# A change to a kernel

A Trainium2 kernel in raw Bass. Each change is traced through the code before it is run; then its result is given, and at the end why.

## The inputs

From the reference program:

~~~python
kernel_name = 'mk_dlrm_tower_d1_rec_r8_7b6c91'
~~~

The reference program's inputs, by name, type and shape:

~~~text
r_dense_features: float32 [512, 128]
ids: int32 [512, 26]
tbl_0: float32 [1250, 128]
tbl_1: float32 [125000, 128]
tbl_2: float32 [1000, 128]
tbl_3: float32 [12500, 128]
tbl_4: float32 [1250, 128]
tbl_5: float32 [1000, 128]
tbl_6: float32 [1250, 128]
tbl_7: float32 [12500, 128]
tbl_8: float32 [1000, 128]
tbl_9: float32 [1250, 128]
tbl_10: float32 [12500, 128]
tbl_11: float32 [12500, 128]
tbl_12: float32 [1250, 128]
tbl_13: float32 [1000, 128]
tbl_14: float32 [1000, 128]
tbl_15: float32 [1250, 128]
tbl_16: float32 [1000, 128]
tbl_17: float32 [1000, 128]
tbl_18: float32 [12500, 128]
tbl_19: float32 [1000, 128]
tbl_20: float32 [12500, 128]
tbl_21: float32 [12500, 128]
tbl_22: float32 [1250, 128]
tbl_23: float32 [12500, 128]
tbl_24: float32 [1250, 128]
tbl_25: float32 [1250, 128]
W_top1: float32 [607, 512]
b_top1: float32 [512]
W_top2: float32 [512, 256]
b_top2: float32 [256]
W_top3: float32 [256, 1]
~~~

## The kernel

This version passes the check below. Lines that stand in the diff are not repeated here, as marked.

~~~python
import numpy as np
import concourse.bass as bass
from concourse import mybir
from contextlib import ExitStack
BATCH, FIELDS, DIM = 512, 26, 128
# ... lines 6 to 33 stand in the diff
PAIR_TILES = 3
PAIR_ROWS = DIAGS * FEATS // PAIR_TILES
def pair_row_order():
    row_of = {}
    row = DIM + FIELDS
    for f in range(FIELDS):
        row_of[(f, FIELDS)] = DIM + f
# ... lines 41 to 47 stand in the diff
               w3, out):
    fp32 = mybir.dt.float32
    fp32r = mybir.dt.float32r
    i32 = mybir.dt.int32
    ALU = mybir.AluOpType
    ACT = mybir.ActivationFunctionType
    J1, J2 = HID1 // 128, HID2 // 128
    H1, H2 = J1 // 2, J2 // 2
    ctx = ExitStack()
    with ctx:
        def sb(name, shape, dt=fp32):
            return ctx.enter_context(nc.sbuf_tensor(name, shape, dt))
        def pb(name, shape):
# ... lines 61 to 80 stand in the diff
        resident = sb("resident", [128, RESIDENT, BATCH])
        feats = sb("feats", [128, GROUPS, QUAD, SLOTS])
        gram = sb("gram", [128, GROUPS, FEATS])
        gram_by_sample = sb("gram_by_sample", [128, FEATS + DIAGS, SLOTS])
        pairs = sb("pairs", [128, DIAGS, FEATS])
        pairs_t = sb("pairs_t", [PAIR_ROWS, PAIR_TILES, TILE])
        h1_t = sb("h1_t", [128, J1, TILE])
        h2_t = sb("h2_t", [128, J2, TILE])
# ... lines 89 to 95 stand in the diff
        b2_sb = sb("b2_sb", [128, J2])
        ones = sb("ones", [128, 128])
        ident = sb("ident", [128, 128])
        feats_ps = [pb(f"feats_ps{i}", [128, PER_BANK, TILE]) for i in range(2)]
# ... lines 100 to 114 stand in the diff
        table_high_split = sem("table_high_split")
        table_low_split = sem("table_low_split")
        dve_one_hot_set = sem("dve_one_hot_set")
        act_one_hot_set = sem("act_one_hot_set")
        distance_set = sem("distance_set")
        looked_up = sem("looked_up")
        lookup_copied = sem("lookup_copied")
        dense_loaded = sem("dense_loaded")
        weights_loaded = sem("weights_loaded")
        ones_set = sem("ones_set")
        ident_set = sem("ident_set")
        padding_set = sem("padding_set")
# ... lines 127 to 133 stand in the diff
        resident_placed = sem("resident_placed")
        chunk_computed = sem("chunk_computed")
        act_diag_copied = sem("act_diag_copied")
        dve_diag_copied = sem("dve_diag_copied")
        gram_turned = sem("gram_turned")
        act_pairs_packed = sem("act_pairs_packed")
        dve_pairs_packed = sem("dve_pairs_packed")
        pairs_turned = sem("pairs_turned")
        act_pairs_copied = sem("act_pairs_copied")
        dve_pairs_copied = sem("dve_pairs_copied")
        h1_computed = sem("h1_computed")
        act_h1_rectified = sem("act_h1_rectified")
        dve_h1_rectified = sem("dve_h1_rectified")
        h2_computed = sem("h2_computed")
        act_h2_rectified = sem("act_h2_rectified")
        dve_h2_rectified = sem("dve_h2_rectified")
        y_computed = sem("y_computed")
        y_copied = sem("y_copied")
        out_written = sem("out_written")
# ... lines 153 to 160 stand in the diff
        def by_slot(first, count):
            return feats[:, :, :, first:first + count].rearrange("p i s n -> p n (i s)")
        def copy_bank(engine_copy, bank):
            n = len(slots_of(bank))
            return engine_copy(by_slot(bank * PER_BANK, n), bank_ps[bank][:, 0:n, :])
        pairs_flat = pairs[:, :, :].rearrange("p k f -> p (k f)")
# ... lines 167 to 172 stand in the diff
            sp.dma_start(ids_sb[:, 0:TILES * GATHERS].rearrange("p (t f) -> p t f", t=TILES),
                         ids_gathered.rearrange("(t p) f -> p t f", p=TILE)).then_inc(ids_loaded, 16)
            def load_table(j):
                rows_first = 112 * LOOKUP_CHUNKS
                sp.dma_start(table[j % TABLE_BUFFERS][0:112, :],
                             lookup_tables[j][0:rows_first, :].rearrange("(p c) d -> p (c d)", c=LOOKUP_CHUNKS)
                             ).then_inc(table_loaded[j % TABLE_BUFFERS], 16)
                sp.dma_start(table[j % TABLE_BUFFERS][112:LOOKUP_PARTS, :],
                             lookup_tables[j][rows_first:, :].rearrange("(p c) d -> p (c d)", c=LOOKUP_CHUNKS)
# ... lines 182 to 190 stand in the diff
            sp.dma_start(w2_sb[:, :, :], w2.rearrange("(j p) n -> p j n", p=128)).then_inc(weights_loaded, 16)
            sp.dma_start(w_dense2_sb[:, :, :], w_dense.rearrange("(c p) n -> p c n", c=2)).then_inc(weights_loaded, 16)
            with nc.allow_non_contiguous_dma(reason="bias and last-layer vectors, one value per partition"):
                sp.dma_start(b1_sb[:, :], b1.rearrange("(j p) -> p j", p=128)).then_inc(weights_loaded, 16)
                sp.dma_start(b2_sb[:, :], b2.rearrange("(j p) -> p j", p=128)).then_inc(weights_loaded, 16)
                sp.dma_start(w3_sb[:, :], w3.rearrange("(j p) o -> p (j o)", p=128)).then_inc(weights_loaded, 16)
            sp.wait_ge(y_copied, TILES)
            sp.dma_start(out, y_row[:, :]).then_inc(out_written, 16)
            sp.wait_ge(out_written, 16)
        @block.gpsimd
        def _(pool):
            nc.gpsimd.iota(row_number_i[:, :], pattern=[[1, LOOKUP_CHUNKS]], base=0,
                           channel_multiplier=LOOKUP_CHUNKS).then_inc(row_number_i_set, 1)
            nc.gpsimd.memset(ones[:, :], 1.0).then_inc(ones_set, 1)
# ... lines 205 to 258 stand in the diff
                    for q in range(CHUNK_GROUPS):
                        i = chunk * CHUNK_GROUPS + q
                        bank, at = q // PER_BANK, q % PER_BANK
                        last = nc.tensor.matmul(
                            gram_ps[chunk % 2][:, bank, at * GRAM_COLS:(at + 1) * GRAM_COLS].rearrange(
                                "p (s g) -> p s g", s=QUAD),
                            feats[:, i, :, :].rearrange("p s f -> p (s f)"),
# ... lines 266 to 281 stand in the diff
                    last = nc.tensor.transpose(pairs_ps[0:PAIR_ROWS, k // 2, (k % 2) * TILE:(k % 2 + 1) * TILE],
# ... lines 283 to 315 stand in the diff
                last = nc.tensor.transpose(pairs_ps[:, 0, t * TILE:(t + 1) * TILE], dense_rows[:, t, :], ident[:, :])
            last.then_inc(dense_transposed, 1)
# ... lines 318 to 331 stand in the diff
                    "p (c q) g -> p c q g", c=2),
                gram_ps[chunk % 2][SLOTS * s:SLOTS * (s + 1), :, 0:PER_BANK * GRAM_COLS].rearrange(
                    "p c (q s g) -> p c q s g", q=PER_BANK, s=QUAD)[:, :, :, s, :])
# ... lines 335 to 408 stand in the diff
            for j in range(LOOKUPS):
                if j + 1 < LOOKUPS:
                    set_one_hot(j + 1)
                if j + 2 < LOOKUPS:
                    split_table_high(j + 2)
# ... lines 414 to 429 stand in the diff
                    nc.vector.tensor_scalar(one_hot[j % 2][c][:, :], lookup_ids[0:LOOKUP_PARTS, j, :],
                                            row_number[0:LOOKUP_PARTS, c:c + 1], None,
# ... lines 432 to 459 stand in the diff
                        last = copy_diagonal(nc.vector.tensor_copy, chunk, s)
                    last.then_inc(dve_diag_copied, 1)
                dve.wait_ge(act_diag_copied, (t + 1) * CHUNKS)
                dve.wait_ge(dve_diag_copied, (t + 1) * CHUNKS)
                nc.vector.transpose(gram_by_sample[:, 0:FEATS, :],
                                    gram[:, :, :].rearrange("p i g -> p g i")).then_inc(gram_turned, 1)
                nc.vector.transpose(gram_by_sample[:, FEATS:FEATS + DIAGS, :],
                                    gram[:, :, 0:DIAGS].rearrange("p i g -> p g i")).then_inc(gram_turned, 1)
# ... lines 468 to 500 stand in the diff
            for j in range(LOOKUPS):
# ... lines 502 to 520 stand in the diff
    ids = np.asarray(inputs["ids"])
    w1 = np.asarray(inputs["W_top1"])
    arrays = {
        "dense": np.ascontiguousarray(inputs["r_dense_features"]),
        "ids_gathered": np.ascontiguousarray(ids[:, GATHERED]),
        "ids_looked_up": np.ascontiguousarray(ids[:, LOOKED_UP].T.reshape(-1)),
        "w_pairs": np.ascontiguousarray(w1[pair_row_order()]),
        "w_dense": np.ascontiguousarray(np.concatenate([w1[:DIM], w1[-DIM:]])),
    }
    tables = [f"tbl_{f}" for f in range(FIELDS)]
    for name in tables + ["b_top1", "W_top2", "b_top2", "W_top3"]:
        arrays[name] = np.ascontiguousarray(inputs[name])
    nc = bacc.Bacc("TRN2", target_bir_lowering=False, num_devices=1)
    ap = {name: nc.dram_tensor("in_" + name, a.shape, mybir.dt.from_np(a.dtype), kind="ExternalInput").ap()
          for name, a in arrays.items()}
    out = nc.dram_tensor("out_y", (BATCH, 1), mybir.dt.float32, kind="ExternalOutput").ap()
    dlrm_tower(nc, ap["dense"], ap["ids_gathered"], ap["ids_looked_up"], [ap[tables[f]] for f in GATHERED],
               [ap[tables[f]] for f in LOOKED_UP], ap["w_pairs"], ap["w_dense"], ap["b_top1"], ap["W_top2"],
               ap["b_top2"], ap["W_top3"], out.rearrange("b o -> o b"))
    r = run_bass_kernel_spmd(nc, [{"in_" + name: a for name, a in arrays.items()}], core_ids=[0])
    return r.results[0]["out_y"]
~~~

## The check

Each version is built for the chip and then run in the instruction-level simulator with its race detector on. The run must end, and the outputs must be finite and agree with the reference within bounds. A version can fail by a data race, a semaphore race, a deadlock, NaN or inf, wrong values, a read of memory that it has not written, or a refusal by the build. The simulator fills memory that was never written with NaN and refuses most reads of bytes that still belong to an earlier tile. The race detector takes semaphore waits and drains, with what follows from them, as order. Queue order serves between TensorE's matmuls and transposes, except in the row-tile case below; on another engine it does not order a compute instruction's write after an earlier compute instruction's read, whatever the distance. It also counts as data races, when nothing orders them, two engines on one PSUM bank and 32-partition quadrant, reads included; two matmuls from different row tiles of one tiling mode into one bank and quadrant; and two Pool instructions in which different Q7 cores both read or both write the same 16 partitions, the cores being counted from each operand's start partition. A wait on an engine's compute instruction covers its earlier compute instructions. Most reads of SBUF or PSUM bytes last written under another tensor's name are refused, padding included.

## Change 1, to the kernel above

~~~diff
--- before.py
+++ after.py
@@ -6,28 +6,33 @@
 HID1, HID2 = 512, 256
 TABLE_ROWS = [1250, 125000, 1000, 12500, 1250, 1000, 1250, 12500, 1000, 1250, 12500, 12500, 1250,
               1000, 1000, 1250, 1000, 1000, 12500, 1000, 12500, 12500, 1250, 12500, 1250, 1250]
-LOOKUPS = 6
+LOOKUPS = 8
 LOOKED_UP = [f for f in range(FIELDS) if TABLE_ROWS[f] == min(TABLE_ROWS)][:LOOKUPS]
 GATHERED = [f for f in range(FIELDS) if f not in LOOKED_UP]
 GATHERS = len(GATHERED)
 LOOKUP_CHUNKS = 8
 LOOKUP_PARTS = min(TABLE_ROWS) // LOOKUP_CHUNKS
 DVE_CHUNKS = 6
+ACT_CHUNKS = LOOKUP_CHUNKS - DVE_CHUNKS
 TILE = 128
 TILES = BATCH // TILE
 QUAD = 4
 GROUPS = TILE // QUAD
 SLOTS = 32
 FEATS = FIELDS + 1
-RESIDENT = LOOKUPS + 1
+RESIDENT = 1 + LOOKUPS
 DIAGS = FEATS // 2
 UNWRAPPED = FEATS - DIAGS
 PER_BANK = 4
 ROW_BANKS = (GATHERS + PER_BANK - 1) // PER_BANK
 DVE_BANKS = [bank for bank in range(ROW_BANKS) if bank % 3 == 2]
 ACT_BANKS = [bank for bank in range(ROW_BANKS) if bank not in DVE_BANKS]
-LATE_BANKS = 4
-TABLE_BUFFERS = 3
+EARLY_BANKS = 2
+LATE_BANKS = 3
+PLACES = 3
+TABLE_BUFFERS = 2
+SPLIT_BUFFERS = 3
+WARM_UP = 9
 GRAM_COLS = QUAD * FEATS
 CHUNKS = 4
 CHUNK_GROUPS = GROUPS // CHUNKS
@@ -41,7 +46,7 @@
         for g in range(f + 1, FIELDS):
             row_of[(f, g)] = row
             row += 1
-    feature = GATHERED + LOOKED_UP + [FIELDS]
+    feature = GATHERED + [FIELDS] + LOOKED_UP
     return np.array([row_of[tuple(sorted((feature[f], feature[(f + k) % FEATS])))]
                      for k in range(1, DIAGS + 1) for f in range(FEATS)])
 def dlrm_tower(nc, dense, ids_gathered, ids_looked_up, gathered_tables, lookup_tables, w_pairs, w_dense, b1, w2, b2,
@@ -61,20 +66,19 @@
             return ctx.enter_context(nc.psum_tensor(name, shape, fp32))
         def sem(name):
             return ctx.enter_context(nc.semaphore(name))
-        ids_sb = sb("ids_sb", [128, (TILES + 1) * GATHERS], i32)
-        tile_ids = sb("tile_ids", [128, GATHERS], i32)
-        rows = sb("rows", [128, GATHERS, DIM])
+        ids_sb = sb("ids_sb", [128, TILES * GATHERS], i32)
+        rows = [sb(f"rows{place}", [128, GATHERS, DIM]) for place in range(PLACES)]
         dense_rows = sb("dense_rows", [128, TILES, DIM])
         lookup_ids = sb("lookup_ids", [128, LOOKUPS, BATCH], i32)
         row_number_i = sb("row_number_i", [128, LOOKUP_CHUNKS], i32)
         row_number = sb("row_number", [128, LOOKUP_CHUNKS])
         minus_row_number = sb("minus_row_number", [128, LOOKUP_CHUNKS])
-        distance = sb("distance", [LOOKUP_PARTS, BATCH])
+        distance = [sb(f"distance{i}", [LOOKUP_PARTS, BATCH]) for i in range(ACT_CHUNKS)]
         table = [sb(f"table{i}", [LOOKUP_PARTS, LOOKUP_CHUNKS * DIM]) for i in range(TABLE_BUFFERS)]
         table_high = [sb(f"table_high{i}", [LOOKUP_PARTS, LOOKUP_CHUNKS * DIM], fp32r)
-                       for i in range(TABLE_BUFFERS)]
+                      for i in range(SPLIT_BUFFERS)]
         table_low = [sb(f"table_low{i}", [LOOKUP_PARTS, LOOKUP_CHUNKS * DIM], fp32r)
-                       for i in range(TABLE_BUFFERS)]
+                      for i in range(SPLIT_BUFFERS)]
         one_hot = [[sb(f"one_hot{i}_{c}", [LOOKUP_PARTS, BATCH], fp32r) for c in range(LOOKUP_CHUNKS)]
                    for i in range(2)]
         dense_si = sb("dense_si", [128, TILES, QUAD, GROUPS])
@@ -89,7 +93,6 @@
         y_row = sb("y_row", [1, BATCH])
         w_pairs_sb = sb("w_pairs_sb", [PAIR_ROWS, PAIR_TILES, HID1])
         w_dense2_sb = sb("w_dense2_sb", [128, 2, HID1])
-        w_dense_sb = sb("w_dense_sb", [128, HID1])
         w2_sb = sb("w2_sb", [128, J1, HID2])
         w3_sb = sb("w3_sb", [128, J2])
         b1_sb = sb("b1_sb", [128, J1])
@@ -100,15 +103,14 @@
         gram_ps = [pb(f"gram_ps{i}", [128, 2, 512]) for i in range(2)]
         pairs_ps = pb("pairs_ps", [128, 2, 512])
         early_gram_ps = [gram_ps[0][:, c, :].rearrange("p (n b) -> p n b", n=PER_BANK) for c in range(2)]
-        bank_ps = [feats_ps[0], feats_ps[1], early_gram_ps[0], early_gram_ps[1], feats_ps[0], feats_ps[1]]
+        bank_ps = [feats_ps[0], feats_ps[1], early_gram_ps[0], early_gram_ps[1], feats_ps[0]]
+        assert ROW_BANKS <= len(bank_ps)
         h1_ps = gram_ps[1][:, :, 0:H1 * TILE].rearrange("p c (j b) -> p c j b", b=TILE)
-        h2_ps = gram_ps[0][:, :, 0:H2 * TILE].rearrange("p c (j b) -> p c j b", b=TILE)
-        y_ps = pairs_ps[0:1, 0, 2 * TILE:3 * TILE]
+        h2_ps = pairs_ps[:, :, 3 * TILE:(3 + H2) * TILE].rearrange("p c (j b) -> p c j b", b=TILE)
+        y_ps = feats_ps[1][0:1, 0, :]
         lookup_ps = [gram_ps[1][:, c, :] for c in range(2)]
         ids_loaded = sem("ids_loaded")
-        ids_staged = sem("ids_staged")
-        first_lookup_ids_loaded = sem("first_lookup_ids_loaded")
-        other_lookup_ids_loaded = sem("other_lookup_ids_loaded")
+        lookup_ids_loaded = [sem(f"lookup_ids_loaded{i}") for i in range(3)]
         table_loaded = [sem(f"table_loaded{i}") for i in range(TABLE_BUFFERS)]
         row_number_i_set = sem("row_number_i_set")
         row_number_set = sem("row_number_set")
@@ -127,7 +129,7 @@
         w_dense_summed = sem("w_dense_summed")
         dense_transposed = sem("dense_transposed")
         dense_copied = sem("dense_copied")
-        gathered = [sem(f"gathered{bank}") for bank in range(ROW_BANKS)]
+        gathered = [[sem(f"gathered{place}_{bank}") for bank in range(ROW_BANKS)] for place in range(PLACES)]
         bank_transposed = sem("bank_transposed")
         act_bank_copied = sem("act_bank_copied")
         dve_bank_copied = sem("dve_bank_copied")
@@ -153,8 +155,6 @@
         WEIGHT_LOADS = 16 * 6
         def slots_of(bank):
             return range(bank * PER_BANK, min((bank + 1) * PER_BANK, GATHERS))
-        EARLY_BANKS = 2
-        EARLY_IDS = EARLY_BANKS * PER_BANK
         dense_si_flat = dense_si[:, :, :, :].rearrange("p t s i -> p (t s i)")
         def tile_columns(t):
             return bass.ds(t * TILE, TILE)
@@ -167,6 +167,9 @@
         def pair_view(first_f, count):
             base = gram_by_sample[:, 1 + first_f, first_f:first_f + 1]
             return bass.AP(base.tensor, base.offset, [list(base.ap[0]), [SLOTS, DIAGS], [SLOTS + 1, count]])
+        def load_lookup_ids(engine, first, end, loaded):
+            engine.dma_start(lookup_ids[:, first:end, :].rearrange("p n b -> p (n b)"),
+                             ids_looked_up[first * BATCH:end * BATCH].partition_broadcast(128)).then_inc(loaded, 16)
         block = ctx.enter_context(nc.Block())
         @block.sync
         def _(sp):
@@ -182,9 +185,11 @@
                              ).then_inc(table_loaded[j % TABLE_BUFFERS], 16)
             load_table(0)
             sp.dma_start(dense_rows[:, :, :], dense.rearrange("(t p) d -> p t d", p=TILE)).then_inc(dense_loaded, 16)
-            for j in range(1, LOOKUPS):
-                if j >= TABLE_BUFFERS:
-                    sp.wait_ge(table_low_split, j - TABLE_BUFFERS + 1)
+            load_lookup_ids(sp, 1, 2, lookup_ids_loaded[1])
+            load_table(1)
+            load_lookup_ids(sp, 2, LOOKUPS, lookup_ids_loaded[2])
+            for j in range(TABLE_BUFFERS, LOOKUPS):
+                sp.wait_ge(table_low_split, j - TABLE_BUFFERS + 1)
                 load_table(j)
             sp.dma_start(w_pairs_sb[:, :, :],
                          w_pairs.rearrange("(t p) n -> p t n", p=PAIR_ROWS)).then_inc(weights_loaded, 16)
@@ -205,54 +210,75 @@
             pool.wait_ge(ones_set, 1)
             nc.gpsimd.affine_select(out=ident[:, :], in_=ones[:, :], compare_op=ALU.is_equal, fill=0.0, base=0,
                                     pattern=[[-1, 128]], channel_multiplier=1).then_inc(ident_set, 1)
-            def gather_tile(t):
+            pool.wait_ge(ids_loaded, 16)
+            for t in range(TILES):
+                place = min(t, PLACES - 1)
                 for bank in range(ROW_BANKS):
-                    if bank == 0:
-                        pool.wait_ge(ids_staged, t * 2 + 1)
-                        pool.nop(nofuse=True)
-                    if bank == EARLY_BANKS:
-                        pool.wait_ge(ids_staged, t * 2 + 2)
+                    if t >= PLACES:
+                        pool.wait_ge(bank_transposed, (t - 1) * ROW_BANKS + bank + 1)
                         pool.nop(nofuse=True)
                     for slot in slots_of(bank):
+                        ids_column = t * GATHERS + slot
                         nc.gpsimd.indirect_dma_start(
-                            out=rows[:, slot, :], out_offset=None, in_=gathered_tables[slot],
-                            in_offset=bass.IndirectOffsetOnAxis(ap=tile_ids[:, slot:slot + 1], axis=0),
-                        ).then_inc(gathered[bank], 16)
-            gather_tile(0)
-            with pool.Fori(1, TILES) as t:
-                gather_tile(t)
+                            out=rows[place][:, slot, :], out_offset=None, in_=gathered_tables[slot],
+                            in_offset=bass.IndirectOffsetOnAxis(ap=ids_sb[:, ids_column:ids_column + 1], axis=0),
+                        ).then_inc(gathered[place][bank], 16)
         @block.tensor
         def _(pe):
             def look_up(j):
                 if j >= 2:
                     pe.wait_ge(lookup_copied, j - 1)
-                pe.wait_ge(table_low_split, j + 1)
+                pe.wait_ge(table_high_split, j + 1)
                 for c in range(LOOKUP_CHUNKS):
                     if c < DVE_CHUNKS:
                         pe.wait_ge(dve_one_hot_set, j * DVE_CHUNKS + c + 1)
                     else:
-                        pe.wait_ge(act_one_hot_set, j * (LOOKUP_CHUNKS - DVE_CHUNKS) + c - DVE_CHUNKS + 1)
-                    cols = slice(c * DIM, (c + 1) * DIM)
-                    nc.tensor.matmul(lookup_ps[j % 2], table_high[j % TABLE_BUFFERS][:, cols], one_hot[j % 2][c][:, :],
-                                     start=(c == 0), stop=False)
-                    last = nc.tensor.matmul(lookup_ps[j % 2], table_low[j % TABLE_BUFFERS][:, cols], one_hot[j % 2][c][:, :],
-                                            start=False, stop=(c == LOOKUP_CHUNKS - 1))
+                        pe.wait_ge(act_one_hot_set, j * ACT_CHUNKS + c - DVE_CHUNKS + 1)
+                    nc.tensor.matmul(lookup_ps[j % 2], table_high[j % SPLIT_BUFFERS][:, c * DIM:(c + 1) * DIM],
+                                     one_hot[j % 2][c][:, :], start=(c == 0), stop=False)
+                pe.wait_ge(table_low_split, j + 1)
+                for c in range(LOOKUP_CHUNKS):
+                    last = nc.tensor.matmul(lookup_ps[j % 2], table_low[j % SPLIT_BUFFERS][:, c * DIM:(c + 1) * DIM],
+                                            one_hot[j % 2][c][:, :], start=False, stop=(c == LOOKUP_CHUNKS - 1))
                 last.then_inc(looked_up, 1)
-            def transpose_bank(t, bank, first):
-                if bank in (2, 3) and not first:
+            def transpose_bank(t, place, bank):
+                if bank in (2, 3) and place > 0:
                     pe.wait_ge(act_diag_copied, t * CHUNKS - 1)
                     pe.wait_ge(dve_diag_copied, t * CHUNKS - 1)
                 if bank >= 4:
                     pe.wait_ge(act_bank_copied, t * len(ACT_BANKS) + (ACT_BANKS.index(bank - 4) + 1))
-                pe.wait_ge(gathered[bank], (t + 1) * (16 * len(slots_of(bank))))
+                tiles_here = t - (PLACES - 2) if place == PLACES - 1 else 1
+                pe.wait_ge(gathered[place][bank], tiles_here * (16 * len(slots_of(bank))))
                 for slot in slots_of(bank):
-                    last = nc.tensor.transpose(bank_ps[bank][:, slot % PER_BANK, :], rows[:, slot, :], ident[:, :])
+                    last = nc.tensor.transpose(bank_ps[bank][:, slot % PER_BANK, :], rows[place][:, slot, :],
+                                               ident[:, :])
                 last.then_inc(bank_transposed, 1)
-            def interact_and_classify(t, followed):
+            def second_layer(t):
+                pe.wait_ge(act_h1_rectified, t + 1)
+                for k in range(J1):
+                    if k == H1:
+                        pe.wait_ge(dve_h1_rectified, t + 1)
+                    for j in range(J2):
+                        last = nc.tensor.matmul(h2_ps[:, j // H2, j % H2, :], w2_sb[:, k, j * 128:(j + 1) * 128],
+                                                h1_t[:, k, :], start=(k == 0), stop=(k == J1 - 1))
+                        if k == J1 - 1 and j % H2 == H2 - 1:
+                            last.then_inc(h2_computed, 1)
+            def third_layer(t):
+                for k in range(J2):
+                    if k == 0:
+                        pe.wait_ge(act_h2_rectified, t + 1)
+                    if k == H2:
+                        pe.wait_ge(dve_h2_rectified, t + 1)
+                    last = nc.tensor.matmul(y_ps, w3_sb[:, k:k + 1], h2_t[:, k, :], start=(k == 0), stop=(k == J2 - 1))
+                last.then_inc(y_computed, 1)
+            def interact_and_classify(t, led, followed):
                 pe.wait_ge(act_bank_copied, t * len(ACT_BANKS) + len(ACT_BANKS))
                 pe.wait_ge(dve_bank_copied, t * len(DVE_BANKS) + len(DVE_BANKS))
                 pe.wait_ge(resident_placed, t + 1)
                 for chunk in range(CHUNKS):
+                    if chunk == 1 and led:
+                        pe.wait_ge(act_h1_rectified, t)
+                        pe.wait_ge(dve_h1_rectified, t)
                     if chunk >= 2:
                         pe.wait_ge(act_diag_copied, t * CHUNKS + (chunk - 1))
                         pe.wait_ge(dve_diag_copied, t * CHUNKS + (chunk - 1))
@@ -266,16 +292,21 @@
                             feats[:, i, :, 0:FEATS], start=True, stop=True)
                     last.then_inc(chunk_computed, 1)
                 if followed:
-                    for bank in range(LATE_BANKS):
-                        transpose_bank(t + 1, bank, False)
+                    for bank in range(EARLY_BANKS):
+                        transpose_bank(t + 1, 2 if led else 1, bank)
+                if led:
+                    second_layer(t - 1)
                 pe.wait_ge(weights_loaded, WEIGHT_LOADS)
                 pe.wait_ge(w_dense_summed, 1)
                 pe.wait_ge(act_diag_copied, t * CHUNKS + CHUNKS)
                 pe.wait_ge(dve_diag_copied, t * CHUNKS + CHUNKS)
                 for j in range(J1):
-                    nc.tensor.matmul(h1_ps[:, j // H1, j % H1, :], w_dense_sb[:, j * 128:(j + 1) * 128],
+                    nc.tensor.matmul(h1_ps[:, j // H1, j % H1, :], w_dense2_sb[:, 0, j * 128:(j + 1) * 128],
                                      dense_si_flat[:, tile_columns(t)], start=(j % H1 == 0), stop=False,
                                      skip_group_check=True)
+                if led:
+                    pe.wait_ge(act_h2_rectified, t)
+                    pe.wait_ge(dve_h2_rectified, t)
                 pe.wait_ge(act_pairs_packed, t + 1)
                 pe.wait_ge(dve_pairs_packed, t + 1)
                 for k in range(PAIR_TILES):
@@ -283,33 +314,29 @@
                                                pairs_flat[:, k * PAIR_ROWS:(k + 1) * PAIR_ROWS], ident[:, :])
                     if k % 2 == 1 or k == PAIR_TILES - 1:
                         last.then_inc(pairs_turned, 1)
+                if led:
+                    if followed:
+                        pe.wait_ge(act_bank_copied, (t + 1) * len(ACT_BANKS) + (ACT_BANKS.index(1) + 1))
+                    third_layer(t - 1)
+                if followed:
+                    for bank in range(EARLY_BANKS, LATE_BANKS):
+                        transpose_bank(t + 1, 2 if led else 1, bank)
                 pe.wait_ge(act_pairs_copied, t + 1)
-                pe.wait_ge(dve_pairs_copied, t + 1)
                 for half in range(2):
-                    for j in range(half * H1, (half + 1) * H1):
-                        for k in range(PAIR_TILES):
+                    for k in range(PAIR_TILES):
+                        if k == PAIR_TILES - 1 and half == 0:
+                            pe.wait_ge(dve_pairs_copied, t + 1)
+                        for j in range(half * H1, (half + 1) * H1):
                             last = nc.tensor.matmul(h1_ps[:, half, j % H1, :],
                                                     w_pairs_sb[:, k, j * 128:(j + 1) * 128], pairs_t[:, k, :],
                                                     start=False, stop=(k == PAIR_TILES - 1), skip_group_check=True)
                     last.then_inc(h1_computed, 1)
-                if followed:
-                    for bank in range(LATE_BANKS, ROW_BANKS):
-                        transpose_bank(t + 1, bank, False)
-                    pe.wait_ge(act_bank_copied, (t + 1) * len(ACT_BANKS) + (ACT_BANKS.index(3) + 1))
-                    pe.wait_ge(dve_bank_copied, (t + 1) * len(DVE_BANKS) + (DVE_BANKS.index(2) + 1))
-                pe.wait_ge(act_h1_rectified, t + 1)
-                pe.wait_ge(dve_h1_rectified, t + 1)
-                for half in range(2):
-                    for j in range(half * H2, (half + 1) * H2):
-                        for k in range(J1):
-                            last = nc.tensor.matmul(h2_ps[:, half, j % H2, :], w2_sb[:, k, j * 128:(j + 1) * 128],
-                                                    h1_t[:, k, :], start=(k == 0), stop=(k == J1 - 1))
-                    last.then_inc(h2_computed, 1)
-                pe.wait_ge(act_h2_rectified, t + 1)
-                pe.wait_ge(dve_h2_rectified, t + 1)
-                for k in range(J2):
-                    last = nc.tensor.matmul(y_ps, w3_sb[:, k:k + 1], h2_t[:, k, :], start=(k == 0), stop=(k == J2 - 1))
-                last.then_inc(y_computed, 1)
+                    if half == 0 and followed:
+                        for bank in range(LATE_BANKS, ROW_BANKS):
+                            transpose_bank(t + 1, 2 if led else 1, bank)
+            pe.wait_ge(ones_set, 1)
+            for _ in range(WARM_UP):
+                nc.tensor.matmul(y_ps, ones[:, 0:1], ones[:, :], start=True, stop=True)
             pe.wait_ge(ident_set, 1)
             pe.wait_ge(dense_loaded, 16)
             for t in range(TILES):
@@ -318,14 +345,17 @@
             for j in range(LOOKUPS):
                 look_up(j)
                 if j < ROW_BANKS:
-                    transpose_bank(0, j, True)
+                    transpose_bank(0, 0, j)
             for bank in range(LOOKUPS, ROW_BANKS):
-                transpose_bank(0, bank, True)
+                transpose_bank(0, 0, bank)
             pe.wait_ge(lookup_copied, LOOKUPS)
             pe.wait_ge(dense_copied, 1)
-            with pe.Fori(0, TILES - 1) as t:
-                interact_and_classify(t, True)
-            interact_and_classify(TILES - 1, False)
+            interact_and_classify(0, False, True)
+            with pe.Fori(1, TILES - 1) as t:
+                interact_and_classify(t, True, True)
+            interact_and_classify(TILES - 1, True, False)
+            second_layer(TILES - 1)
+            third_layer(TILES - 1)
         def copy_diagonal(engine_copy, chunk, s):
             return engine_copy(
                 gram[SLOTS * s:SLOTS * (s + 1), chunk * CHUNK_GROUPS:(chunk + 1) * CHUNK_GROUPS, :].rearrange(
@@ -335,74 +365,76 @@
         ACT_SAMPLES = 2
         @block.scalar
         def _(act):
-            def load_lookup_ids(first, end, loaded):
-                act.dma_start(lookup_ids[:, first:end, :].rearrange("p n b -> p (n b)"),
-                              ids_looked_up[first * BATCH:end * BATCH].partition_broadcast(128)).then_inc(loaded, 16)
             def split_table_high(j):
                 act.wait_ge(table_loaded[j % TABLE_BUFFERS], (j // TABLE_BUFFERS + 1) * 32)
-                if j >= TABLE_BUFFERS:
-                    act.wait_ge(looked_up, j - TABLE_BUFFERS + 1)
-                nc.scalar.copy(table_high[j % TABLE_BUFFERS][:, :], table[j % TABLE_BUFFERS][:, :]).then_inc(table_high_split, 1)
+                if j >= SPLIT_BUFFERS:
+                    act.wait_ge(looked_up, j - SPLIT_BUFFERS + 1)
+                nc.scalar.copy(table_high[j % SPLIT_BUFFERS][:, :], table[j % TABLE_BUFFERS][:, :]
+                               ).then_inc(table_high_split, 1)
             def copy_lookup(j):
                 act.wait_ge(looked_up, j + 1)
-                nc.scalar.copy(resident[:, j, :], lookup_ps[j % 2]).then_inc(lookup_copied, 1)
+                if j == LOOKUPS - 1:
+                    act.wait_ge(resident_placed, 1)
+                nc.scalar.copy(resident[:, 1 + j, :], lookup_ps[j % 2]).then_inc(lookup_copied, 1)
             def copy_transposed_bank(t, bank):
                 act.wait_ge(bank_transposed, t * ROW_BANKS + (bank + 1))
                 copy_bank(nc.scalar.copy, bank).then_inc(act_bank_copied, 1)
             def set_one_hot(j):
                 if j == 0:
                     act.wait_ge(row_number_set, 1)
-                    act.wait_ge(first_lookup_ids_loaded, 16)
-                if j == 1:
-                    act.wait_ge(other_lookup_ids_loaded, 16)
+                act.wait_ge(lookup_ids_loaded[min(j, 2)], 16)
                 if j >= 2:
                     act.wait_ge(looked_up, j - 1)
-                for c in range(DVE_CHUNKS, LOOKUP_CHUNKS):
-                    done = j * (LOOKUP_CHUNKS - DVE_CHUNKS) + c - DVE_CHUNKS
-                    if done > 0:
-                        act.wait_ge(act_one_hot_set, done)
-                    nc.scalar.activation(distance[:, :], lookup_ids[0:LOOKUP_PARTS, j, :], ACT.Abs,
+                if j > 0:
+                    act.wait_ge(act_one_hot_set, j * ACT_CHUNKS)
+                for n in range(ACT_CHUNKS):
+                    c = DVE_CHUNKS + n
+                    nc.scalar.activation(distance[n][:, :], lookup_ids[0:LOOKUP_PARTS, j, :], ACT.Abs,
                                          bias=minus_row_number[0:LOOKUP_PARTS, c:c + 1]).then_inc(distance_set, 1)
-                    act.wait_ge(distance_set, done + 1)
-                    nc.scalar.activation(one_hot[j % 2][c][:, :], distance[:, :], ACT.Relu, bias=1.0,
+                for n in range(ACT_CHUNKS):
+                    act.wait_ge(distance_set, j * ACT_CHUNKS + n + 1)
+                    nc.scalar.activation(one_hot[j % 2][DVE_CHUNKS + n][:, :], distance[n][:, :], ACT.Relu, bias=1.0,
                                          scale=-1.0).then_inc(act_one_hot_set, 1)
-            def interact_and_classify(t, followed):
+            def rectify_second_layer(t):
+                act.wait_ge(h2_computed, t * 2 + 1)
+                for j in range(H2):
+                    last = nc.scalar.activation(h2_t[:, j, :], h2_ps[:, 0, j, :], ACT.Relu, bias=b2_sb[:, j:j + 1])
+                last.then_inc(act_h2_rectified, 1)
+            def copy_result(t):
+                act.wait_ge(y_computed, t + 1)
+                nc.scalar.copy(y_row[:, tile_columns(t)].rearrange("p (i s) -> p s i", s=QUAD),
+                               y_ps.rearrange("p (s i) -> p s i", s=QUAD)).then_inc(y_copied, 1)
+            def interact_and_classify(t, led, followed):
                 for chunk in range(CHUNKS):
                     act.wait_ge(chunk_computed, t * CHUNKS + (chunk + 1))
                     for s in range(ACT_SAMPLES):
                         last = copy_diagonal(nc.scalar.copy, chunk, s)
                     last.then_inc(act_diag_copied, 1)
                 if followed:
-                    copy_transposed_bank(t + 1, 0)
-                    copy_transposed_bank(t + 1, 1)
+                    for bank in range(EARLY_BANKS):
+                        copy_transposed_bank(t + 1, bank)
                 act.wait_ge(gram_turned, t * 2 + 1)
                 nc.scalar.copy(pairs[:, :, 0:UNWRAPPED], pair_view(0, UNWRAPPED)).then_inc(act_pairs_packed, 1)
+                if led:
+                    rectify_second_layer(t - 1)
                 act.wait_ge(pairs_turned, t * 2 + 1)
                 nc.scalar.copy(pairs_t[:, 0:2, :].rearrange("p k b -> p (k b)"),
                                pairs_ps[0:PAIR_ROWS, 0, 0:2 * TILE]).then_inc(act_pairs_copied, 1)
-                if followed:
-                    copy_transposed_bank(t + 1, 3)
+                if led:
+                    copy_result(t - 1)
                 act.wait_ge(weights_loaded, WEIGHT_LOADS)
                 act.wait_ge(h1_computed, t * 2 + 1)
                 for j in range(H1):
                     last = nc.scalar.activation(h1_t[:, j, :], h1_ps[:, 0, j, :], ACT.Relu, bias=b1_sb[:, j:j + 1])
                 last.then_inc(act_h1_rectified, 1)
                 if followed:
-                    for bank in ACT_BANKS[3:]:
+                    for bank in ACT_BANKS[EARLY_BANKS:]:
                         copy_transposed_bank(t + 1, bank)
-                act.wait_ge(h2_computed, t * 2 + 1)
-                for j in range(H2):
-                    last = nc.scalar.activation(h2_t[:, j, :], h2_ps[:, 0, j, :], ACT.Relu, bias=b2_sb[:, j:j + 1])
-                last.then_inc(act_h2_rectified, 1)
-                act.wait_ge(y_computed, t + 1)
-                nc.scalar.copy(y_row[:, tile_columns(t)].rearrange("p (i s) -> p s i", s=QUAD),
-                               y_ps.rearrange("p (s i) -> p s i", s=QUAD)).then_inc(y_copied, 1)
-            load_lookup_ids(0, 1, first_lookup_ids_loaded)
+            load_lookup_ids(act, 0, 1, lookup_ids_loaded[0])
             split_table_high(0)
-            load_lookup_ids(1, LOOKUPS, other_lookup_ids_loaded)
             set_one_hot(0)
             act.wait_ge(dense_transposed, 1)
-            nc.scalar.copy(resident[:, LOOKUPS, :], pairs_ps[:, 0, :])
+            nc.scalar.copy(resident[:, 0, :], pairs_ps[:, 0, :])
             nc.scalar.copy(dense_si[:, :, :, :], pairs_ps[:, 0, :].rearrange("p (t i s) -> p t s i", t=TILES, s=QUAD)
                            ).then_inc(dense_copied, 1)
             split_table_high(1)
@@ -414,16 +446,16 @@
                 copy_lookup(j)
                 if j in ACT_BANKS:
                     copy_transposed_bank(0, j)
-            with act.Fori(0, TILES - 1) as t:
-                interact_and_classify(t, True)
-            interact_and_classify(TILES - 1, False)
+            interact_and_classify(0, False, True)
+            with act.Fori(1, TILES - 1) as t:
+                interact_and_classify(t, True, True)
+            interact_and_classify(TILES - 1, True, False)
+            rectify_second_layer(TILES - 1)
+            copy_result(TILES - 1)
         @block.vector
         def _(dve):
             def set_one_hot(j):
-                if j == 0:
-                    dve.wait_ge(first_lookup_ids_loaded, 16)
-                if j == 1:
-                    dve.wait_ge(other_lookup_ids_loaded, 16)
+                dve.wait_ge(lookup_ids_loaded[min(j, 2)], 16)
                 if j >= 2:
                     dve.wait_ge(looked_up, j - 1)
                 for c in range(DVE_CHUNKS):
@@ -432,28 +464,21 @@
                                             ALU.is_equal).then_inc(dve_one_hot_set, 1)
             def split_table_low(j):
                 dve.wait_ge(table_high_split, j + 1)
-                nc.vector.tensor_tensor(table_low[j % TABLE_BUFFERS][:, :], table[j % TABLE_BUFFERS][:, :], table_high[j % TABLE_BUFFERS][:, :],
-                                        ALU.subtract).then_inc(table_low_split, 1)
-            def stage_ids(t, bank):
-                if bank == EARLY_BANKS - 1:
-                    dve.wait_ge(bank_transposed, t * ROW_BANKS + EARLY_BANKS)
-                    nc.vector.tensor_copy(tile_ids[:, 0:EARLY_IDS],
-                                          ids_sb[:, bass.ds(t * GATHERS + GATHERS, EARLY_IDS)]
-                                          ).then_inc(ids_staged, 1)
-                if bank == ROW_BANKS - 1:
-                    dve.wait_ge(bank_transposed, t * ROW_BANKS + ROW_BANKS)
-                    nc.vector.tensor_copy(tile_ids[:, EARLY_IDS:GATHERS],
-                                          ids_sb[:, bass.ds(t * GATHERS + (GATHERS + EARLY_IDS), GATHERS - EARLY_IDS)]
-                                          ).then_inc(ids_staged, 1)
+                nc.vector.tensor_tensor(table_low[j % SPLIT_BUFFERS][:, :], table[j % TABLE_BUFFERS][:, :],
+                                        table_high[j % SPLIT_BUFFERS][:, :], ALU.subtract).then_inc(table_low_split, 1)
             def copy_transposed_bank(t, bank):
-                if bank in DVE_BANKS:
-                    dve.wait_ge(bank_transposed, t * ROW_BANKS + (bank + 1))
-                    copy_bank(nc.vector.tensor_copy, bank).then_inc(dve_bank_copied, 1)
-                stage_ids(t, bank)
+                dve.wait_ge(bank_transposed, t * ROW_BANKS + (bank + 1))
+                copy_bank(nc.vector.tensor_copy, bank).then_inc(dve_bank_copied, 1)
             def place_resident(t):
                 nc.vector.tensor_copy(by_slot(GATHERS, RESIDENT),
                                       resident[:, :, tile_columns(t)]).then_inc(resident_placed, 1)
-            def interact_and_classify(t, followed):
+            def rectify_second_layer(t):
+                dve.wait_ge(h2_computed, t * 2 + 2)
+                for j in range(H2, J2):
+                    last = nc.vector.tensor_scalar(h2_t[:, j, :], h2_ps[:, 1, j - H2, :], b2_sb[:, j:j + 1], 0.0,
+                                                   ALU.add, ALU.max)
+                last.then_inc(dve_h2_rectified, 1)
+            def interact_and_classify(t, led, followed):
                 for chunk in range(CHUNKS):
                     dve.wait_ge(chunk_computed, t * CHUNKS + (chunk + 1))
                     for s in range(ACT_SAMPLES, QUAD):
@@ -468,33 +493,24 @@
                 dve.wait_ge(gram_turned, t * 2 + 2)
                 nc.vector.tensor_copy(pairs[:, :, UNWRAPPED:FEATS],
                                       pair_view(UNWRAPPED, FEATS - UNWRAPPED)).then_inc(dve_pairs_packed, 1)
+                if led:
+                    rectify_second_layer(t - 1)
                 dve.wait_ge(pairs_turned, t * 2 + 2)
                 nc.vector.tensor_copy(pairs_t[:, 2, :], pairs_ps[0:PAIR_ROWS, 1, 0:TILE]).then_inc(dve_pairs_copied, 1)
                 if followed:
-                    for bank in range(LATE_BANKS):
+                    place_resident(t + 1)
+                    for bank in DVE_BANKS:
                         copy_transposed_bank(t + 1, bank)
-                    place_resident(t + 1)
                 dve.wait_ge(h1_computed, t * 2 + 2)
                 for j in range(H1, J1):
                     last = nc.vector.tensor_scalar(h1_t[:, j, :], h1_ps[:, 1, j - H1, :], b1_sb[:, j:j + 1], 0.0,
                                                    ALU.add, ALU.max)
                 last.then_inc(dve_h1_rectified, 1)
-                if followed:
-                    for bank in range(LATE_BANKS, ROW_BANKS):
-                        copy_transposed_bank(t + 1, bank)
-                dve.wait_ge(h2_computed, t * 2 + 2)
-                for j in range(H2, J2):
-                    last = nc.vector.tensor_scalar(h2_t[:, j, :], h2_ps[:, 1, j - H2, :], b2_sb[:, j:j + 1], 0.0,
-                                                   ALU.add, ALU.max)
-                last.then_inc(dve_h2_rectified, 1)
-            nc.vector.memset(ids_sb[:, TILES * GATHERS:(TILES + 1) * GATHERS], 0)
             nc.vector.memset(feats[:, :, :, FEATS:SLOTS], 0.0).then_inc(padding_set, 1)
             dve.wait_ge(row_number_i_set, 1)
             nc.vector.tensor_copy(row_number[:, :], row_number_i[:, :])
             nc.vector.tensor_scalar(minus_row_number[:, :], row_number_i[:, :], -1.0, None,
                                     ALU.mult).then_inc(row_number_set, 1)
-            dve.wait_ge(ids_loaded, 16)
-            nc.vector.tensor_copy(tile_ids[:, :], ids_sb[:, 0:GATHERS]).then_inc(ids_staged, 2)
             dve.wait_ge(row_number_set, 1)
             set_one_hot(0)
             split_table_low(0)
@@ -502,19 +518,23 @@
                 if j + 1 < LOOKUPS:
                     set_one_hot(j + 1)
                     split_table_low(j + 1)
-                if j < ROW_BANKS:
+                if j in DVE_BANKS:
                     copy_transposed_bank(0, j)
-            for bank in range(LOOKUPS, ROW_BANKS):
-                copy_transposed_bank(0, bank)
+            dve.wait_ge(dense_copied, 1)
+            dve.wait_ge(lookup_copied, LOOKUPS - 1)
+            nc.vector.tensor_copy(by_slot(GATHERS, RESIDENT - 1), resident[:, 0:RESIDENT - 1, 0:TILE])
+            dve.wait_ge(looked_up, LOOKUPS)
+            nc.vector.tensor_copy(by_slot(GATHERS + RESIDENT - 1, 1), lookup_ps[(LOOKUPS - 1) % 2][:, 0:TILE]
+                                  ).then_inc(resident_placed, 1)
             dve.wait_ge(lookup_copied, LOOKUPS)
-            dve.wait_ge(dense_copied, 1)
-            place_resident(0)
             dve.wait_ge(weights_loaded, WEIGHT_LOADS)
-            nc.vector.tensor_tensor(w_dense_sb[:, :], w_dense2_sb[:, 0, :], w_dense2_sb[:, 1, :],
+            nc.vector.tensor_tensor(w_dense2_sb[:, 0, :], w_dense2_sb[:, 0, :], w_dense2_sb[:, 1, :],
                                     ALU.add).then_inc(w_dense_summed, 1)
-            with dve.Fori(0, TILES - 1) as t:
-                interact_and_classify(t, True)
-            interact_and_classify(TILES - 1, False)
+            interact_and_classify(0, False, True)
+            with dve.Fori(1, TILES - 1) as t:
+                interact_and_classify(t, True, True)
+            interact_and_classify(TILES - 1, True, False)
+            rectify_second_layer(TILES - 1)
 def kernel(**inputs):
     import concourse.bacc as bacc
     from concourse.bass_utils import run_bass_kernel_spmd
~~~

### Trace

Step 1. Hunks in order.
- Constants: LOOKUPS 8, EARLY_BANKS 2, LATE_BANKS 3, PLACES 3, TABLE_BUFFERS 2, SPLIT_BUFFERS 3, WARM_UP 9; GATHERS follows.
- `feature`: dense moves ahead of the looked-up fields.
- SBUF: three `rows`, two `distance`; `tile_ids` and `w_dense_sb` go.
- PSUM: `bank_ps` has five entries, `h2_ps` sits in `pairs_ps`, `y_ps` in `feats_ps[1]`.
- Semaphores: `lookup_ids_loaded[3]`, `gathered[place][bank]`; `ids_staged` goes.
- SP: load order. Pool: unrolled gathers reading `ids_sb`.
- PE: split lookup, layers two and three delayed by one tile, warm-up matmuls.
- ACT and DVE: new set-up, delayed rectification, `resident` order, direct slot 26 copy, in-place weight sum.

Step 2. Constants. Tables of 1000 rows are 2, 5, 8, 13, 14, 16, 17, 19: eight, so LOOKED_UP is full. GATHERS = 18, ROW_BANKS = 5, DVE_BANKS = [2], ACT_BANKS = [0,1,3,4], RESIDENT = 9; 18 + 9 = 27 = FEATS. LOOKUP_PARTS = 125, ACT_CHUNKS = 2.

Step 3. Feature order. `resident[:, 0, :]` holds dense and lands in slot 18; `resident[:, 1 + j, :]` lands in slot 19 + j. That is `GATHERED + [FIELDS] + LOOKED_UP`, and the weight rows are permuted by the same list.

Step 4. Space. Large SBUF items per partition: rows 27648, one_hot 32768, split tables 24576, tables 8192, resident 18432, feats 16384, lookup_ids 16384; everything together is about 185000 bytes, against about 208 KiB usable. PSUM: 2 + 4 + 2 = 8 banks.

Step 5. Gathers. Do the counts fit? Tiles 0, 1, 2, 3 use places 0, 1, 2, 2. `tiles_here` is 1 for places 0 and 1; for place 2 it is t - 1, so 1 and 2, times 64 (32 for bank 4). Tile 3 overwrites `rows[2]` after `bank_transposed` >= 10 + bank + 1, which is tile 2's transpose of that bank. That transpose followed PE's wait on `gathered[2][bank]`, so the new increments cannot race with that wait. PE passes 1 from the unlooped tile 0 and 2 from the loop, for tiles 2 and 3. Ids are covered by `ids_loaded` >= 16.

Step 6. Tables. `load_table(j)` waits `table_low_split` >= j - 1, so DVE has finished with table j-2, and DVE had waited on ACT's high split. `table_high[j % 3]` is rewritten after `looked_up` >= j - 2, which is lookup j-3; that lookup had waited for its low split, so DVE's read is over too. DVE's write of `table_low[j % 3]` inherits the order through `table_high_split`. Can this cycle? ACT trip 0 needs table 2, which needs low split 0, done by DVE before its loop. Middle trip 3: ACT's split 5 needs low split 3, done in DVE's trip 2, which needs high split 3 from ACT's trip 1. No cycle.

Step 7. One-hots. `distance[n]` is rewritten after `act_one_hot_set` >= 2j, and read after `distance_set` >= 2j + n + 1. `one_hot[j % 2]` waits `looked_up` >= j - 1, lookup j-2. PE expects 2j + c - 5 for c = 6, 7: 2j+1 and 2j+2. Ids: semaphore 0 covers field 0, 1 covers 1, 2 covers 2 to 7.

Step 8. Lookup accumulation. The high matmuls start with c = 0, the low ones stop at c = 7, and nothing else writes that bank in between. The bank's previous result is copied by `lookup_copied` >= j - 1.

Step 9. Last lookup. ACT and DVE both read `gram_ps[1]` bank 1. DVE waits `lookup_copied` >= 7 and `looked_up` >= 8, then increments `resident_placed`; ACT's copy 7 waits for that. The reads are ordered, and neither needs the other's later work. PE then waits `lookup_copied` >= 8 before reusing the bank. Slots 18 to 25 come from `resident` 0 to 7, dense being covered by `dense_copied`.
One doubt is the shape: `by_slot(26, 1)` is [128, 1, 128] and the source [128, 128]. Element counts agree, 128 per partition. Whether the builder demands equal rank is not printed and the Trainium skill does not say, so a small risk remains.

Step 10. `h2_ps` in `pairs_ps`, columns 384 to 511. With J2 = 2 the two groups lie in different banks, so each `start` at k = 0 clears only its own bank. Second layer of t-1 follows PE's waits for `act_pairs_copied` and `dve_pairs_copied` >= t in the preceding trip. Pair transposes wait `act_h2_rectified` and `dve_h2_rectified` >= t, so no reader shares the bank. After the first `h2_computed` PE writes bank 1 while ACT reads bank 0.

Step 11. `y_ps` in `feats_ps[1]`. Before third layer t-1, PE waits `act_bank_copied` >= 4(t+1) + 2, bank 1 of tile t+1. In the last trip bank 1 of tile 3 was copied at the top. The next transpose of bank 1 comes after chunk 1's `act_h1_rectified` wait, and ACT ran `copy_result` before that rectification. Final `third_layer(3)` waits `act_h2_rectified` >= 4, which follows `copy_result(2)` on ACT. Warm-up results are never read and `ones_set` guards their operands.

Step 12. h1 and gram banks. Chunk 1 with `led` waits both h1 rectifications of t-1. Chunk 0 uses `gram_ps[0]`, where banks 2 and 3 were staged; the opening waits 4t + 4 and t + 1 cover both copies. Dense matmuls start each h1 bank once; the pair matmuls accumulate with k outside, all `start=False`. `pairs_t[:, 2]` is covered by the `dve_pairs_copied` wait at k = 2 in half 0, ahead of half 1.

Step 13. Other reuse. `gram` is rewritten for t+1 after `chunk_computed`, which follows `resident_placed` t+2, issued by DVE after both turns. `place_resident(t+1)` follows DVE's wait on all four chunks of t. `h1_t`, `h2_t` and `pairs_t` are each rewritten after a PE increment later than their last matmul reader.

Step 14. Order in trip t = 1. PE: chunks, banks 0 and 1, second layer 0, dense part, wait for h2 rectified, pairs, wait for bank 1, third layer 0, bank 2, half 0, banks 3 and 4, half 1. ACT: diagonals, banks 0 and 1, pack, h2, pairs, y, h1, banks 3 and 4. DVE: diagonals, turns, pack, h2, pairs, resident, bank 2, h1. Every wait points backwards; bank 4 needs count 4(t+1)+1, given by bank 0. Tail: second layer 3, h2, third layer 3, y; `y_copied` reaches 4.

Step 15. In-place sum on `w_dense2_sb` waits for six loads (96), and PE waits `w_dense_summed`.

Step 16. No fault found. The riskiest new access is DVE's read of `lookup_ps[1]` beside ACT's, closed by `act.wait_ge(resident_placed, 1)`. The remaining risk is the rank mismatch of step 9. The forecast is a pass.

Verdict before the run: it passes the check (chance of passing: 80 in 100).

### Result

The version passed the check.

## Why change 1 passed

A near version failed with a data race:

~~~text
PsumBankConflict: PSUM bank conflict (core 0): Activation READ(gram_ps1) and the earlier DVE READ(gram_ps1) both use PSUM bank 5, partitions 0-31, and nothing orders them: the earlier instruction is DVE instruction #62 and engine Activation is only synchronized with DVE instructions through #60.
Prior Instruction I-1256 : DVE TensorCopy wait:S[looked_up]>=8 out=[dt.float32@feats_set+26:[[4096, 128], [32, 128]]] in=[dt.float32@gram_ps1_set+512:[[1024, 128], [1, 128]]]  update:S[resident_placed]++1
[cut]
~~~

From that version to this one:

~~~diff
--- before.py
+++ after.py
@@ -104,8 +104,9 @@
         pairs_ps = pb("pairs_ps", [128, 2, 512])
         early_gram_ps = [gram_ps[0][:, c, :].rearrange("p (n b) -> p n b", n=PER_BANK) for c in range(2)]
-        bank_ps = [feats_ps[0], feats_ps[1], early_gram_ps[0], early_gram_ps[1], feats_ps[0], feats_ps[1]]
+        bank_ps = [feats_ps[0], feats_ps[1], early_gram_ps[0], early_gram_ps[1], feats_ps[0]]
+        assert ROW_BANKS <= len(bank_ps)
         h1_ps = gram_ps[1][:, :, 0:H1 * TILE].rearrange("p c (j b) -> p c j b", b=TILE)
         h2_ps = pairs_ps[:, :, 3 * TILE:(3 + H2) * TILE].rearrange("p c (j b) -> p c j b", b=TILE)
-        y_ps = pairs_ps[0:1, 0, 2 * TILE:3 * TILE]
+        y_ps = feats_ps[1][0:1, 0, :]
         lookup_ps = [gram_ps[1][:, c, :] for c in range(2)]
         ids_loaded = sem("ids_loaded")
@@ -304,4 +305,7 @@
                                      dense_si_flat[:, tile_columns(t)], start=(j % H1 == 0), stop=False,
                                      skip_group_check=True)
+                if led:
+                    pe.wait_ge(act_h2_rectified, t)
+                    pe.wait_ge(dve_h2_rectified, t)
                 pe.wait_ge(act_pairs_packed, t + 1)
                 pe.wait_ge(dve_pairs_packed, t + 1)
@@ -312,4 +316,6 @@
                         last.then_inc(pairs_turned, 1)
                 if led:
+                    if followed:
+                        pe.wait_ge(act_bank_copied, (t + 1) * len(ACT_BANKS) + (ACT_BANKS.index(1) + 1))
                     third_layer(t - 1)
                 if followed:
@@ -368,4 +374,6 @@
             def copy_lookup(j):
                 act.wait_ge(looked_up, j + 1)
+                if j == LOOKUPS - 1:
+                    act.wait_ge(resident_placed, 1)
                 nc.scalar.copy(resident[:, 1 + j, :], lookup_ps[j % 2]).then_inc(lookup_copied, 1)
             def copy_transposed_bank(t, bank):
~~~

The change makes DVE copy the last lookup straight from PSUM: `lookup_ps[(LOOKUPS - 1) % 2][:, 0:TILE]`. ACT's `copy_lookup(7)` reads the same bank, and both start from `looked_up` >= 8, which orders neither against the other.

The line that keeps it right is `act.wait_ge(resident_placed, 1)` under `if j == LOOKUPS - 1`. DVE's slot 26 copy carries the first `resident_placed` increment, so ACT reads after it completes. No cycle arises: before that increment DVE needs `lookup_copied` only up to LOOKUPS - 1 = 7, which `copy_lookup(6)` supplies.

The near version lacks that wait. Its message names the DVE TensorCopy with `S[looked_up]>=8`, input `gram_ps1_set+512` (the second `gram_ps[1]` bank, bank 5) and update `S[resident_placed]++1`. It says Activation is synchronized only through DVE #60, while the read is #62. The Activation instruction is cut off; it is likely `copy_lookup(7)`.

The deciding rule is that two engines on one PSUM bank and 32-partition quadrant need an order, reads included. The check's text, the message and the Trainium skill's PSUM page agree. That page reports ScalarE and VectorE reads colliding on the chip, with an error status and mostly wrong data. The near version was not run on a chip.

The trace in hindsight. The forecast was right, by step 9: it found both engines reading `gram_ps[1]` bank 1 and closed it with ACT's `resident_placed` wait, then checked that neither side needs the other's later work. Step 16 named this as the riskiest access. Recounted: 18 gathered fields, 5 row banks, 9 resident slots, gathered counts of 64 and 128 on place 2 (32 and 64 for bank 4), and four `y_copied` increments all hold.

Step 9's open doubt, whether the builder takes [128, 1, 128] against [128, 128], is settled by the pass. The near message also prints both operands with 128 partitions and 128 elements, the size-1 dimension gone.

To carry over. When a change lets a second engine read a PSUM bank and 32-partition quadrant that another engine already reads after the same semaphore value, look for a wait that orders the two reads, and check that the first reader does not need the second's completion.
